# A change to a kernel

A Trainium2 kernel in raw Bass. Each change is traced through the code before it is run; then its result is given, and at the end why.

## The kernel

This version passes the check below. Parts that the changes do not touch are left out, as marked.

~~~python
from contextlib import ExitStack
import concourse.bass as bass
from concourse import mybir
F32 = mybir.dt.float32
F32R = mybir.dt.float32r
BF16 = mybir.dt.bfloat16
I32 = mybir.dt.int32
ALU = mybir.AluOpType
ACT = mybir.ActivationFunctionType
AX_X = mybir.AxisListType.X
P = 128
EPS = 1e-5
TOP_K = 2
RSQRT_C = 0.9185584209116459
RSQRT_K = 0.27141074355784134 * (1 - 1.9e-7)
RSQRT_A1, RSQRT_A0 = -4.253164463819023, 5.291916161234017
RSQRT_B1, RSQRT_B0 = -0.9063260470190041, 1.713536060778617
def xattn_moe_kernel(nc: bass.Bass, x, ctx_kv, g1, be1, mix_w, mix_b, g2, be2, router_w, w1, b1, w2, b2, out):
    B, S, D = x.shape
    SK = ctx_kv.shape[1]
    E, _, F = w1.shape
    T = B * S // P
    TB = S // P
    KC = SK // P
    FC = F // P
    N = B * S
    Q_STEP = S // KC
# ... lines 28 to 35 stand in the diff
    ROWS = NCH + 4
    G1, BE1, G2, BE2 = (slice(NCH + i, NCH + i + 1) for i in range(4))
    x_tok = x.rearrange("b (n p) d -> p (b n) d", p=P)
    x_scale_rows = x.rearrange("b (j s) d -> (b j) s d", s=Q_STEP)[:, 0, :]
    out_tok = out.rearrange("b (n p) d -> p (b n) d", p=P)
# ... lines 41 to 44 left out
    with ExitStack() as stack:
        def sb(name, shape, dt=F32):
            return stack.enter_context(nc.sbuf_tensor(name, shape, dt))
        def sem(name):
            return stack.enter_context(nc.semaphore(name))
        bank = [stack.enter_context(nc.psum_tensor(f"bank{i}", [P, 512], F32)) for i in range(8)]
        kT_ps, prep_ps, scale_ps, qT_ps = [bank[3], bank[4]], bank[0], [bank[1], bank[2]], [bank[5], bank[6]]
# ... lines 52 to 62 stand in the diff
        row_select = sb("row_select", [QR, QR, P])
        xs = sb("xs", [P, T, D])
        xrows = sb("xrows", [QR, D])
        kv = sb("kv", [P, B, KC, D])
        const_rows = sb("const_rows", [ROWS, P])
        const_cols = sb("const_cols", [P, ROWS])
        mixw = sb("mixw", [P, D])
        mixw1 = sb("mixw1", [P, D])
        mixwg = sb("mixwg", [P, D])
        mixwc = sb("mixwc", [P, D])
        be1_wide = sb("be1_wide", [P, P])
        mixb = sb("mixb", [P, D])
        be1_mixed = sb("be1_mixed", [P, D])
        mix_const = sb("mix_const", [P, D])
        routw = sb("routw", [P, E])
        b2s = sb("b2s", [E, D])
        w1s = sb("w1s", [P, E, F])
        w2s = sb("w2s", [P, E, FC, D])
        w1h = sb("w1h", [P, E, F], F32R)
        w1l = sb("w1l", [P, E, F], F32R)
        w2h = sb("w2h", [P, E, FC, D], F32R)
# ... lines 84 to 100 stand in the diff
        kT = sb("kT", [P, B, SK])
        kTs = sb("kTs", [P, B, SK])
        negmax = sb("negmax", [P, T])
        probs = sb("probs", [P, T, SK])
        probsum = sb("probsum", [P, T])
        probrec = sb("probrec", [P, T])
        pT = sb("pT", [P, T, SK])
        x1 = sb("x1", [P, T, D])
        x1T = sb("x1T", [P, T, P])
        x1c = sb("x1c", [P, T, D])
# ... lines 111 to 117 stand in the diff
        n2h = sb("n2h", [P, N], F32R)
        n2l = sb("n2l", [P, N], F32R)
        negtop = sb("negtop", [P, T])
        lshift = sb("lshift", [P, T, E])
        gate = sb("gate", [P, T, 2 * E])
# ... lines 123 to 130 left out
        weight_all = sb("weight_all", [P, E, N])
        hid, y_part, acc = probs, pT[:, 0:2], pT[:, 2]
        hidh = sb("hidh", [P, H_BUFS, N], F32R)
        hidl = sb("hidl", [P, H_BUFS, N], F32R)
        result = sb("result", [P, T, D])
        warm = sb("warm", [P, 1])
        zeros = sb("zeros", [P, 512], BF16)
        xrows_in, x_in, kv_in = sem("xrows_in"), [sem(f"x_in{b}") for b in range(B)], [sem(f"kv_in{b}") for b in range(B)]
        rows_in, mixw_in, mixb_in, routw_in, b2_in = (sem(n) for n in ("rows_in", "mixw_in", "mixb_in", "routw_in", "b2_in"))
        w1_in = [sem(f"w1_in{e}") for e in range(E)]
        w2_in = [sem(f"w2_in{e}") for e in range(E)]
        pool_step, ident_ready, center_ready, select_ready, mixw1_ready, mix_const_ready, warm_set = (
            sem(n) for n in ("pool_step", "ident_ready", "center_ready", "select_ready", "mixw1_ready", "mix_const_ready", "warm_set"))
# ... lines 144 to 158 stand in the diff
        w1h_ready, w2h_ready, w1l_ready, w2l_ready = (sem(n) for n in ("w1h_ready", "w2h_ready", "w1l_ready", "w2l_ready"))
        hid_mm, hid_ready, hidh_ready, hidl_ready, hid_used, y_part_ready, acc_ready = (
            sem(n) for n in ("hid_mm", "hid_ready", "hidh_ready", "hidl_ready", "hid_used", "y_part_ready", "acc_ready"))
        last_y_ready, last_part_ready, acc_tp, resid_acc_ready, last_yT_tp, result_ready, out_done = (
            sem(n) for n in ("last_y_ready", "last_part_ready", "acc_tp", "resid_acc_ready", "last_yT_tp", "result_ready", "out_done"))
# ... lines 164 to 169 stand in the diff
        def _(sp):
            sp.dma_start(xrows[:], x_scale_rows).then_inc(xrows_in, 16)
            for b in range(B):
                sp.dma_start(xs[:, b * TB:(b + 1) * TB], x_tok[:, b * TB:(b + 1) * TB]).then_inc(x_in[b], 16)
            for b in range(B):
                sp.dma_start(kv[:, b], kv_tok[b]).then_inc(kv_in[b], 16)
            sp.dma_start(const_rows[0:NCH, :], b1.rearrange("e (c p) -> (e c) p", p=P)).then_inc(rows_in, 16)
            for i, v in enumerate((g1, be1, g2, be2)):
                sp.dma_start(const_rows[NCH + i:NCH + i + 1, :], v.rearrange("(o d) -> o d", o=1)).then_inc(rows_in, 16)
# ... lines 179 to 196 left out
        def _(pool):
# ... lines 198 to 206 left out
            nc.gpsimd.tensor_scalar(centering[:], ident[:], -1.0 / D, None, ALU.add).then_inc(center_ready, 1)
            pool.wait_ge(mixw_in, 16)
            nc.gpsimd.tensor_tensor(mixw1[:], mixw[:], ident[:], ALU.add).then_inc(mixw1_ready, 1)
            def low_parts(e):
                pool.wait_ge(w1h_ready, e + 1)
                nc.gpsimd.tensor_tensor(w1l[:, e], w1s[:, e], w1h[:, e].bitcast(F32), ALU.subtract).then_inc(w1l_ready, 1)
                pool.wait_ge(w2h_ready, e + 1)
                nc.gpsimd.tensor_tensor(w2l[:, e], w2s[:, e], w2h[:, e].bitcast(F32), ALU.subtract).then_inc(w2l_ready, 1)
            low_parts(0)
# ... lines 216 to 232 stand in the diff
                    pool.wait_ge(y_part_ready, e + 1)
                    pool.wait_ge(acc_ready, e)
                    nc.gpsimd.tensor_tensor(acc, acc, y_part[:, e % 2], ALU.add).then_inc(acc_ready, 1)
        @block.scalar
        def _(act):
            act.wait_ge(warm_set, 1)
            nc.scalar.activation(warm[:], warm[:], ACT.Exp)
            def keys_turned(b):
# ... lines 241 to 250 stand in the diff
                if b == 0:
                    keys_turned(1)
            act.wait_ge(const_tp, 1)
            nc.scalar.copy(const_cols[:], prep_ps[:, 0:ROWS]).then_inc(const_ready, 1)
            act.wait_ge(const_ready, 1)
            act.wait_ge(mixw1_ready, 1)
            nc.scalar.activation(mixwg[:], mixw1[:], ACT.Copy, scale=const_cols[:, G1]).then_inc(mixwg_ready, 1)
            nc.scalar.activation(be1_wide[:], ident[:], ACT.Identity, bias=const_cols[:, BE1], scale=0.0).then_inc(be1_ready, 1)
            def softmax(i):
                act.wait_ge(negmax_ready, i + 1)
                nc.scalar.activation(probs[:, i], score_ps[i][:], ACT.Exp, bias=negmax[:, i:i + 1],
                                     accum_out=probsum[:, i:i + 1]).then_inc(prob_ready, 1)
            def half_pT(i):
                act.wait_ge(pT_tp, i + 1)
                nc.scalar.copy(pT[:, i, 0:256], pT_ps[i][0][:, 0:256]).then_inc(pT_act, 1)
# ... lines 266 to 271 stand in the diff
            act.wait_ge(prep_mm, 1)
            nc.scalar.copy(mixwc[:], prep_ps[:, 0:D]).then_inc(mixwc_ready, 1)
# ... lines 274 to 300 stand in the diff
                    act.wait_ge(hidl_ready, n - H_BUFS + 1)
                nc.scalar.activation(hid[:, n % H_BUFS], hid_ps[n % H_BANKS][:], ACT.Silu,
                                     bias=const_cols[:, n:n + 1]).then_inc(hid_ready, 1)
            def high_part(n):
                act.wait_ge(hid_ready, n + 1)
                if n >= H_BUFS:
                    act.wait_ge(hid_used, n - H_BUFS + 1)
                nc.scalar.copy(hidh[:, n % H_BUFS], hid[:, n % H_BUFS]).then_inc(hidh_ready, 1)
            for n in range(NCH - 1):
# ... lines 310 to 313 left out
            buf = n % H_BUFS
            act.wait_ge(hidl_ready, n - H_BUFS + 1)
            for half in range(2):
# ... lines 317 to 322 left out
                act.wait_ge(hid_ready, n + half + 1)
                nc.scalar.copy(hidh[:, buf, tok(half)], hid[:, buf, tok(half)]).then_inc(hidh_ready, 1)
        @block.vector
        def _(dve):
            steps = [0]
            def step(ins):
                steps[0] += 1
# ... lines 330 to 368 stand in the diff
                dve.wait_ge(w2_in[e], 16)
                nc.vector.tensor_copy(w2h[:, e], w2s[:, e]).then_inc(w2h_ready, 1)
            nc.vector.memset(zeros[:], 0.0).then_inc(zeros_ready, 1)
            nc.vector.memset(warm[:], 0.0).then_inc(warm_set, 1)
            nc.vector.memset(gate[:], -1.0).then_inc(pads_ready, 1)
            step(nc.vector.memset(wanted[:], -1.0))
            step(nc.vector.memset(meanvar[:], 1.0))
            dve.wait_ge(xrows_in, 16)
            step(nc.vector.bn_stats(stats[0:QR, T], xrows[:]))
            for i in range(T):
                dve.wait_ge(x_in[i // TB], 16)
                step(nc.vector.bn_stats(stats[:, i], xs[:, i]))
            settle()
            step(nc.vector.bn_aggr(meanvar[0:QR, T], stats[0:QR, T]))
            for i in range(T):
                step(nc.vector.bn_aggr(meanvar[:, i], stats[:, i]))
# ... lines 385 to 396 stand in the diff
                nc.vector.tensor_tensor(kTs[:, b], kT[:, b], scale_ps[b][:], ALU.mult).then_inc(kTs_ready, 1)
            weight_high(0)
            def row_max(i):
                dve.wait_ge(score_ready, i + 1)
                nc.vector.reduce_max(negmax[:, i:i + 1], score_ps[i][:], AX_X, negate=True).then_inc(negmax_ready, 1)
# ... lines 402 to 404 left out
            def recip_sum(i):
                dve.wait_ge(prob_ready, i + 1)
                step(nc.vector.reciprocal(probrec[:, i:i + 1], probsum[:, i:i + 1]))
            def attended(i):
                settle()
                dve.wait_ge(attn_ready, i + 1)
                nc.vector.scalar_tensor_tensor(out=x1[:, i], in0=attn_ps[i][:, 0:D], scalar=probrec[:, i:i + 1],
                                               in1=xs[:, i], op0=ALU.mult, op1=ALU.add).then_inc(x1_ready, 1)
# ... lines 413 to 491 stand in the diff
                settle()
                step(nc.vector.reciprocal(gate_rec[:], gate_sum[:]))
                step(nc.vector.tensor_copy(wanted[:, :, 0:TOP_K], top8[:, :, 0:TOP_K]))
            def route_pick():
                settle()
                for i in range(T):
                    step(nc.vector.match_replace(gate_rest[:, i], wanted[:, i], gate[:, i], 0.0))
                settle()
                step(nc.vector.tensor_tensor(picked[:], gate[:, :, 0:E], gate_rest[:, :, 0:E], ALU.subtract))
            def route_weights():
# ... lines 502 to 504 left out
            def route_turned():
                dve.wait_ge(weightT_tp, 1)
                nc.vector.tensor_copy(weightT[:], weightT_ps[0:E, :]).then_inc(weightT_ready, 1)
            def low_part(n):
# ... lines 509 to 511 left out
                nc.vector.tensor_tensor(hidl[:, n % H_BUFS], hid[:, n % H_BUFS], hidh[:, n % H_BUFS].bitcast(F32),
                                        ALU.subtract).then_inc(hidl_ready, 1)
            def weigh(e):
                dve.wait_ge(hid_used, (e + 1) * FC)
# ... lines 516 to 540 stand in the diff
            for half in range(2):
                dve.wait_ge(hidh_ready, n + half + 1)
                nc.vector.tensor_tensor(hidl[:, buf, tok(half)], hid[:, buf, tok(half)], hidh[:, buf, tok(half)].bitcast(F32),
                                        ALU.subtract).then_inc(hidl_ready, 1)
            dve.wait_ge(resid_ready, T)
            dve.wait_ge(acc_tp, 1)
            for half in range(2):
                nc.vector.tensor_tensor(flat(resid_acc, half), accT_ps[half][:, 0:S], flat(resid, half),
# ... lines 549 to 560 left out
        def _(pe):
# ... lines 562 to 569 left out
            for b in range(B):
                pe.wait_ge(kv_in[b], 16)
                for j in range(KC):
                    last = turn(kT_ps[b], j, kv[:, b, j])
                last.then_inc(kT_tp, 1)
            pe.wait_ge(qrows_ready, 1)
            pe.wait_ge(select_ready, 1)
            for b in range(B):
                for j in range(KC):
                    last = nc.tensor.matmul(scale_ps[b][:, j * P:(j + 1) * P], row_select[:, b * KC + j], qrows[:],
# ... lines 580 to 589 stand in the diff
            nc.tensor.transpose(prep_ps[:, 0:ROWS], const_rows[:], ident[0:ROWS, 0:ROWS]).then_inc(const_tp, 1)
            def scores(i):
                pe.wait_ge(qT_ready, i // TB + 1)
                pe.wait_ge(kTs_ready, i // TB + 1)
                if i == 1:
                    pe.wait_ge(kT_ready, B)
                nc.tensor.matmul(score_ps[i][:], qT[:, i * P:(i + 1) * P], kTs[:, i // TB], start=True,
# ... lines 597 to 603 left out
            def turn_probs(i):
# ... lines 605 to 609 left out
                for j in range(KC):
                    last = turn(pT_ps[i][j // 2], j % 2, probs[:, i, j * P:(j + 1) * P])
                last.then_inc(pT_tp, 1)
            def attend(i):
                pe.wait_ge(pT_act, i + 1)
                pe.wait_ge(pT_dve, i + 1)
                for j in range(KC):
                    last = nc.tensor.matmul(attn_ps[i][:, 0:D], pT[:, i, j * P:(j + 1) * P], kv[:, i // TB, j],
                                            start=(j == 0), stop=(j == KC - 1))
                last.then_inc(attn_ready, 1)
            def turn_x1(i):
                pe.wait_ge(x1_ready, i + 1)
                turn(x1T_ps[i], 0, x1[:, i]).then_inc(x1T_tp, 1)
            def mix(i):
                pe.wait_ge(x1T_ready, i + 1)
# ... lines 625 to 631 stand in the diff
            prepare_mix()
            scores(2)
            turn_probs(0)
            scores(3)
# ... lines 636 to 644 left out
            attend(3)
            turn_x1(2)
            mix(1)
            turn_x1(3)
# ... lines 649 to 677 stand in the diff
                    three_passes(hid_ps[n % H_BANKS][:], w1h[:, e, w], w1l[:, e, w], n2h[:], n2l[:], True,
                                 True).then_inc(hid_mm, 1)
                    return
                for half in range(2):
                    pe.wait_ge(hid_ready, n + half - H_BANKS + 1)
                    three_passes(hid_ps[(n + half) % H_BANKS][:, 0:S], w1h[:, e, w], w1l[:, e, w], n2h[:, tok(half)],
                                 n2l[:, tok(half)], True, True).then_inc(hid_mm, 1)
            def project(n):
# ... lines 686 to 696 stand in the diff
                    if c == FC - 1:
                        pe.wait_ge(hidl_ready, n + half + 1)
                    last = three_passes(last_y_ps[half][:, 0:S], w2h[:, e, c], w2l[:, e, c], hidh[:, buf, tok(half)],
                                        hidl[:, buf, tok(half)], c == 0, c == FC - 1)
                    if c == FC - 1:
                        last.then_inc(last_y_ready, 1)
                if c < FC - 1:
                    last.then_inc(hid_used, 1)
            def turn_weights():
                pe.wait_ge(weight_ready, 1)
                for i in range(T):
                    last = nc.tensor.transpose(weightT_ps[0:E, i * P:(i + 1) * P], weight[:, i], ident[:])
                last.then_inc(weightT_tp, 1)
            def weighted_b2():
# ... lines 711 to 724 stand in the diff
                last = turn(accT_ps[i // TB], i % TB, acc[:, i * P:(i + 1) * P])
            last.then_inc(acc_tp, 1)
            project(NCH - 1)
            for half in range(2):
                pe.wait_ge(last_part_ready, half + 1)
                for k in range(TB):
                    i = half * TB + k
                    last = turn(last_yT_ps[half], k, y_part[:, (E - 1) % 2, i * P:(i + 1) * P])
# ... lines 733 to 751 left out
~~~

## The check

Each version is built for the chip and then run in the instruction-level simulator with its race detector on. The run must end, and the outputs must be finite and agree with the reference within bounds. A version can fail by a data race, a semaphore race, a deadlock, NaN or inf, wrong values, a read of memory that it has not written, or a refusal by the build. The simulator fills memory that was never written with NaN and refuses most reads of bytes that still belong to an earlier tile. The race detector takes semaphore waits and drains, with what follows from them, as order. Queue order serves between TensorE's matmuls and transposes, except in the row-tile case below; on another engine it does not order a compute instruction's write after an earlier compute instruction's read, whatever the distance. It also counts as data races, when nothing orders them, two engines on one PSUM bank and 32-partition quadrant, reads included; two matmuls from different row tiles of one tiling mode into one bank and quadrant; and two Pool instructions in which different Q7 cores both read or both write the same 16 partitions, the cores being counted from each operand's start partition. A wait on an engine's compute instruction covers its earlier compute instructions. Most reads of SBUF or PSUM bytes last written under another tensor's name are refused, padding included.

## Change 1, to the kernel above

~~~diff
--- before.py
+++ after.py
@@ -28,8 +28,9 @@
     QR = B * KC
     assert D == P and KC == 4 and N == 512 and B == 2
     NCH = E * FC
-    H_BANKS = 3
+    H_BANKS = 4
     H_BUFS = 4
+    Y_BANKS = 3
     LAG = 3
     WARM_START = 10
     WARM_NORMS = 26
@@ -52,11 +53,11 @@
         score_ps = [bank[7], bank[3], bank[4], bank[5]]
         pT_ps = [(bank[1], bank[2]), (bank[6], bank[7]), (bank[3], bank[1]), (bank[4], bank[5])]
         attn_ps = [bank[2], bank[6], bank[3], bank[4]]
-        x1T_ps, mix_ps = [bank[7], bank[1], bank[5], bank[2]], bank[0]
-        n2T_ps, logit_ps = [bank[6], bank[3]], bank[4]
-        hid_ps, y_ps = [bank[5], bank[7], bank[1]], [bank[0], bank[2]]
-        weightT_ps, b2_ps = bank[6], bank[3]
-        last_y_ps, accT_ps, last_yT_ps = [bank[2], bank[3]], [bank[4], bank[6]], [bank[0], bank[5]]
+        x1T_ps, mix_ps = [bank[7], bank[1], bank[5], bank[2]], [bank[0], bank[1]]
+        n2T_ps, logit_ps = [bank[6], bank[3]], [bank[4], bank[2]]
+        hid_ps, y_ps = [bank[5], bank[7], bank[1], bank[6]], [bank[0], bank[2], bank[4]]
+        weightT_ps = b2_ps = bank[3]
+        last_y_ps, accT_ps, last_yT_ps = [bank[2], bank[3]], [bank[4], bank[7]], [bank[0], bank[1]]
         warm_ps = bank[7]
         ident = sb("ident", [P, P])
         centering = sb("centering", [P, P])
@@ -84,17 +85,16 @@
         w2l = sb("w2l", [P, E, FC, D], F32R)
         stats = sb("stats", [P, T + 1, 6])
         meanvar = sb("meanvar", [P, T + 1, 2])
-        var_eps = sb("var_eps", [P, 2 * T])
-        guess = sb("guess", [P, 2 * T])
-        guess_k = sb("guess_k", [P, 2 * T])
-        square = sb("square", [P, 2 * T])
-        ratio = sb("ratio", [P, 2 * T])
-        quad_a = sb("quad_a", [P, 2 * T])
-        quad_b = sb("quad_b", [P, 2 * T])
+        var_eps = sb("var_eps", [P, 4 * T])
+        guess = sb("guess", [P, 4 * T])
+        guess_k = sb("guess_k", [P, 4 * T])
+        square = sb("square", [P, 4 * T])
+        ratio = sb("ratio", [P, 4 * T])
+        quad_a = sb("quad_a", [P, 4 * T])
+        quad_b = sb("quad_b", [P, 4 * T])
         rstd0 = sb("rstd0", [P, T + 1])
         rstd1 = sb("rstd1", [P, 2 * T])
         rstd2 = sb("rstd2", [P, T])
-        xc = sb("xc", [P, T, D])
         qn = sb("qn", [P, T, D])
         qrows = sb("qrows", [QR, D])
         qT = sb("qT", [P, N])
@@ -111,7 +111,7 @@
         z = sb("z", [P, T, D])
         zb = sb("zb", [P, T, D])
         x2 = sb("x2", [P, T, D])
-        x2c, u2 = xc, qn
+        u2 = qn
         resid = sb("resid", [P, T, D])
         resid_acc = sb("resid_acc", [P, T, D])
         n2T = sb("n2T", [P, N])
@@ -144,15 +144,15 @@
         const_tp, const_ready, mixwg_ready, be1_ready, prep_mm, mixwc_ready, be1_mixed_ready = (
             sem(n) for n in ("const_tp", "const_ready", "mixwg_ready", "be1_ready", "prep_mm", "mixwc_ready", "be1_mixed_ready"))
         dve_step, zeros_ready = sem("dve_step"), sem("zeros_ready")
-        kT_tp, kT_ready, rstd0_ready, xc_ready, qrows_ready, scale_mm, kTs_ready, qn_dve, qn_act, qT_tp, qT_ready = (
-            sem(n) for n in ("kT_tp", "kT_ready", "rstd0_ready", "xc_ready", "qrows_ready", "scale_mm", "kTs_ready", "qn_dve",
-                             "qn_act", "qT_tp", "qT_ready"))
+        kT_tp, kT_ready, rstd0_ready, qrows_ready, scale_mm, kTs_ready, qn_ready, qT_tp, qT_ready = (
+            sem(n) for n in ("kT_tp", "kT_ready", "rstd0_ready", "qrows_ready", "scale_mm", "kTs_ready", "qn_ready", "qT_tp",
+                             "qT_ready"))
         score_ready, negmax_ready, prob_ready, pT_tp, pT_act, pT_dve, attn_ready, x1_ready = (
             sem(n) for n in ("score_ready", "negmax_ready", "prob_ready", "pT_tp", "pT_act", "pT_dve", "attn_ready", "x1_ready"))
         x1T_tp, x1T_ready, mix_ready, x1c_ready, rstd1_ready, z_ready, zb_ready, zb_dve, x2_ready = (
             sem(n) for n in ("x1T_tp", "x1T_ready", "mix_ready", "x1c_ready", "rstd1_ready", "z_ready", "zb_ready", "zb_dve", "x2_ready"))
-        x2c_ready, rstd2_ready, u2_dve, u2_act, u2_tp, n2T_ready, n2h_ready, n2l_ready, resid_ready = (
-            sem(n) for n in ("x2c_ready", "rstd2_ready", "u2_dve", "u2_act", "u2_tp", "n2T_ready", "n2h_ready", "n2l_ready", "resid_ready"))
+        rstd2_ready, u2_ready, u2_tp, n2T_ready, n2h_ready, n2l_ready, resid_ready = (
+            sem(n) for n in ("rstd2_ready", "u2_ready", "u2_tp", "n2T_ready", "n2h_ready", "n2l_ready", "resid_ready"))
         logit_ready, lshift_ready, gate_ready, pads_ready, weight_ready, weightT_tp, weightT_ready = (
             sem(n) for n in ("logit_ready", "lshift_ready", "gate_ready", "pads_ready", "weight_ready", "weightT_tp", "weightT_ready"))
         weights_out, spread_in, b2_ready = sem("weights_out"), [sem(f"spread_in{e}") for e in range(E)], sem("b2_ready")
@@ -164,6 +164,8 @@
         block = stack.enter_context(nc.Block())
         def tok(b):
             return slice(b * S, (b + 1) * S)
+        def pair(b):
+            return slice(b * TB, (b + 1) * TB)
         def flat(tile, b):
             return tile[:, b * TB:(b + 1) * TB].rearrange("p t d -> p (t d)")
         @block.sync
@@ -216,17 +218,17 @@
             pool.wait_ge(mixb_in, 16)
             pool.wait_ge(be1_mixed_ready, 1)
             nc.gpsimd.tensor_tensor(mix_const[:], be1_mixed[:], mixb[:], ALU.add).then_inc(mix_const_ready, 1)
+            pool.wait_ge(mix_const_ready, 1)
+            for i in range(TB):
+                pool.wait_ge(z_ready, i + 1)
+                nc.gpsimd.tensor_tensor(zb[:, i], z[:, i], mix_const[:], ALU.add).then_inc(zb_ready, 1)
             low_parts(1)
-            low_parts(2)
-            pool.wait_ge(mix_const_ready, 1)
-            for i in range(TB, T):
-                pool.wait_ge(z_ready, i - TB + 1)
-                nc.gpsimd.tensor_tensor(zb[:, i], z[:, i], mix_const[:], ALU.add).then_inc(zb_ready, 1)
             for i in range(T):
                 pool.wait_ge(x2_ready, i + 1)
                 nc.gpsimd.tensor_tensor(resid[:, i], x1[:, i], x2[:, i], ALU.add).then_inc(resid_ready, 1)
+            low_parts(2)
             low_parts(3)
-            for e in range(E - 2):
+            for e in range(E - 1):
                 if e + 4 < E:
                     low_parts(e + 4)
                 if e:
@@ -241,10 +243,6 @@
                 act.wait_ge(kT_tp, b + 1)
                 nc.scalar.copy(kT[:, b], kT_ps[b][:]).then_inc(kT_ready, 1)
             keys_turned(0)
-            act.wait_ge(rstd0_ready, 1)
-            act.wait_ge(xc_ready, T)
-            for i in range(TB, T):
-                nc.scalar.activation(qn[:, i], xc[:, i], ACT.Copy, scale=rstd0[:, i:i + 1]).then_inc(qn_act, 1)
             for b in range(B):
                 act.wait_ge(qT_tp, b + 1)
                 nc.scalar.copy(qT[:, tok(b)], qT_ps[b][:, 0:S]).then_inc(qT_ready, 1)
@@ -266,6 +264,12 @@
             def x1_turned(i):
                 act.wait_ge(x1T_tp, i + 1)
                 nc.scalar.copy(x1T[:, i], x1T_ps[i][:, 0:P]).then_inc(x1T_ready, 1)
+            def first_high(e):
+                act.wait_ge(w1_in[e], 16)
+                nc.scalar.copy(w1h[:, e], w1s[:, e]).then_inc(w1h_ready, 1)
+            def second_high(e):
+                act.wait_ge(w2_in[e], 16)
+                nc.scalar.copy(w2h[:, e], w2s[:, e]).then_inc(w2h_ready, 1)
             softmax(0)
             softmax(1)
             half_pT(0)
@@ -274,27 +278,31 @@
             nc.scalar.copy(be1_mixed[:], prep_ps[:, D:2 * D]).then_inc(be1_mixed_ready, 1)
             softmax(2)
             half_pT(1)
+            act.wait_ge(w1h_ready, 1)
+            first_high(1)
             softmax(3)
             half_pT(2)
             x1_turned(0)
             half_pT(3)
-            for i in range(1, T):
-                x1_turned(i)
+            x1_turned(1)
+            act.wait_ge(w2h_ready, 1)
+            second_high(1)
             act.wait_ge(rstd1_ready, 1)
-            act.wait_ge(x1c_ready, T)
-            for i in range(TB, T):
-                nc.scalar.activation(z[:, i], x1c[:, i], ACT.Copy, scale=rstd1[:, T + i:T + i + 1]).then_inc(z_ready, 1)
-            act.wait_ge(rstd2_ready, 1)
-            act.wait_ge(x2c_ready, T)
-            for i in range(TB, T):
-                nc.scalar.activation(u2[:, i], x2c[:, i], ACT.Copy, scale=rstd2[:, i:i + 1]).then_inc(u2_act, 1)
+            act.wait_ge(x1c_ready, TB)
+            x1_turned(2)
+            for i in range(TB):
+                nc.scalar.activation(z[:, i], x1c[:, i], ACT.Copy, scale=rstd1[:, TB + i:TB + i + 1]).then_inc(z_ready, 1)
+            x1_turned(3)
+            for e in (2, 3):
+                first_high(e)
+                second_high(e)
+            act.wait_ge(pads_ready, 1)
             for b in range(B):
                 act.wait_ge(u2_tp, b + 1)
                 nc.scalar.activation(n2T[:, tok(b)], n2T_ps[b][:, 0:S], ACT.Identity, bias=const_cols[:, BE2],
                                      scale=const_cols[:, G2]).then_inc(n2T_ready, 1)
-            act.wait_ge(lshift_ready, 1)
-            act.wait_ge(pads_ready, 1)
-            nc.scalar.activation(gate[:, :, 0:E], lshift[:], ACT.Exp).then_inc(gate_ready, 1)
+                act.wait_ge(lshift_ready, b + 1)
+                nc.scalar.activation(gate[:, pair(b), 0:E], lshift[:, pair(b)], ACT.Exp).then_inc(gate_ready, 1)
             def silu(n):
                 act.wait_ge(hid_mm, n + 1)
                 if n >= H_BUFS:
@@ -330,39 +338,41 @@
                 ins.then_inc(dve_step, 1)
             def settle():
                 dve.wait_ge(dve_step, steps[0])
-            def rsqrt(y, done, fillers):
-                n = y.shape[1]
-                v, g, gk, sq, r = var_eps[:, 0:n], guess[:, 0:n], guess_k[:, 0:n], square[:, 0:n], ratio[:, 0:n]
-                qa, qb = quad_a[:, 0:n], quad_b[:, 0:n]
-                fillers = list(fillers)
-                def fill(count):
-                    for _ in range(min(count, len(fillers))):
-                        fillers.pop(0)()
-                step(nc.vector.tensor_scalar(g.bitcast(I32), v.bitcast(I32), 1, 0x7FFFFFFF, ALU.logical_shift_right,
-                                             ALU.bitwise_xor))
-                fill(1)
-                settle()
-                step(nc.vector.scalar_tensor_tensor(out=sq, in0=g, scalar=2.0 ** -66, in1=g, op0=ALU.mult, op1=ALU.mult))
-                step(nc.vector.tensor_scalar(gk, g, RSQRT_K * RSQRT_C ** 0.5 * 2.0 ** -65.5, None, ALU.mult))
-                fill(1)
-                settle()
-                step(nc.vector.scalar_tensor_tensor(out=r, in0=sq, scalar=RSQRT_C * 2.0 ** -65, in1=v, op0=ALU.mult,
-                                                    op1=ALU.mult))
-                fill(1)
-                settle()
-                step(nc.vector.scalar_tensor_tensor(out=qb, in0=r, scalar=RSQRT_B1, in1=r, op0=ALU.add, op1=ALU.mult))
-                step(nc.vector.scalar_tensor_tensor(out=qa, in0=r, scalar=RSQRT_A1, in1=r, op0=ALU.add, op1=ALU.mult))
-                fill(1)
-                settle()
-                step(nc.vector.scalar_tensor_tensor(out=qb, in0=qb, scalar=RSQRT_B0, in1=gk, op0=ALU.add, op1=ALU.mult))
-                fill(len(fillers))
-                settle()
-                nc.vector.scalar_tensor_tensor(out=y, in0=qa, scalar=RSQRT_A0, in1=qb, op0=ALU.add,
+            last_step = {}
+            def norm_step(cols, *instructions):
+                for ins in instructions:
+                    step(ins)
+                last_step[cols.start] = steps[0]
+            def after_last(cols):
+                dve.wait_ge(dve_step, last_step[cols.start])
+            def seed(c):
+                after_last(c)
+                norm_step(c, nc.vector.tensor_scalar(guess[:, c].bitcast(I32), var_eps[:, c].bitcast(I32), 1, 0x7FFFFFFF,
+                                                     ALU.logical_shift_right, ALU.bitwise_xor))
+            def squares(c):
+                after_last(c)
+                norm_step(c, nc.vector.scalar_tensor_tensor(out=square[:, c], in0=guess[:, c], scalar=2.0 ** -66,
+                                                            in1=guess[:, c], op0=ALU.mult, op1=ALU.mult))
+                norm_step(c, nc.vector.tensor_scalar(guess_k[:, c], guess[:, c], RSQRT_K * RSQRT_C ** 0.5 * 2.0 ** -65.5,
+                                                     None, ALU.mult))
+            def ratios(c):
+                after_last(c)
+                norm_step(c, nc.vector.scalar_tensor_tensor(out=ratio[:, c], in0=square[:, c], scalar=RSQRT_C * 2.0 ** -65,
+                                                            in1=var_eps[:, c], op0=ALU.mult, op1=ALU.mult))
+            def quadratics(c):
+                after_last(c)
+                norm_step(c, nc.vector.scalar_tensor_tensor(out=quad_b[:, c], in0=ratio[:, c], scalar=RSQRT_B1,
+                                                            in1=ratio[:, c], op0=ALU.add, op1=ALU.mult))
+                norm_step(c, nc.vector.scalar_tensor_tensor(out=quad_a[:, c], in0=ratio[:, c], scalar=RSQRT_A1,
+                                                            in1=ratio[:, c], op0=ALU.add, op1=ALU.mult))
+            def second_factor(c):
+                after_last(c)
+                norm_step(c, nc.vector.scalar_tensor_tensor(out=quad_b[:, c], in0=quad_b[:, c], scalar=RSQRT_B0,
+                                                            in1=guess_k[:, c], op0=ALU.add, op1=ALU.mult))
+            def finish(c, y, done):
+                after_last(c)
+                nc.vector.scalar_tensor_tensor(out=y, in0=quad_a[:, c], scalar=RSQRT_A0, in1=quad_b[:, c], op0=ALU.add,
                                                op1=ALU.mult).then_inc(done, 1)
-                dve.wait_ge(done, 1)
-            def centered(dst, src, done):
-                return [lambda i=i: nc.vector.tensor_scalar(dst[:, i], src[:, i], meanvar[:, i, 0:1], None,
-                                                            ALU.subtract).then_inc(done, 1) for i in range(T)]
             def weight_high(e):
                 dve.wait_ge(w1_in[e], 16)
                 nc.vector.tensor_copy(w1h[:, e], w1s[:, e]).then_inc(w1h_ready, 1)
@@ -385,12 +395,20 @@
             settle()
             step(nc.vector.tensor_scalar(var_eps[:, 0:T + 1], meanvar[:, :, 1], EPS, None, ALU.add))
             settle()
-            rsqrt(rstd0[:], rstd0_ready, centered(xc, xs, xc_ready))
+            norm0 = slice(0, T + 1)
+            last_step[norm0.start] = steps[0]
+            seed(norm0)
+            squares(norm0)
+            ratios(norm0)
+            quadratics(norm0)
+            second_factor(norm0)
+            finish(norm0, rstd0[:], rstd0_ready)
+            dve.wait_ge(rstd0_ready, 1)
             nc.vector.tensor_scalar(qrows[:], xrows[:], meanvar[0:QR, T, 0:1], rstd0[0:QR, T:T + 1], ALU.subtract,
                                     ALU.mult).then_inc(qrows_ready, 1)
-            dve.wait_ge(xc_ready, T)
-            for i in range(TB):
-                nc.vector.tensor_scalar(qn[:, i], xc[:, i], rstd0[:, i:i + 1], None, ALU.mult).then_inc(qn_dve, 1)
+            for i in range(T):
+                nc.vector.tensor_scalar(qn[:, i], xs[:, i], meanvar[:, i, 0:1], rstd0[:, i:i + 1], ALU.subtract,
+                                        ALU.mult).then_inc(qn_ready, 1)
             for b in range(B):
                 dve.wait_ge(kT_ready, b + 1)
                 dve.wait_ge(scale_mm, b + 1)
@@ -413,79 +431,144 @@
             def x1_stats(i):
                 dve.wait_ge(x1_ready, i + 1)
                 step(nc.vector.bn_stats(stats[:, i], x1[:, i]))
+            norm1 = [slice(b * 2 * TB, (b + 1) * 2 * TB) for b in range(B)]
+            norm2 = [slice(2 * T + b * TB, 2 * T + (b + 1) * TB) for b in range(B)]
+            def aggregate(c, b):
+                settle()
+                for i in range(b * TB, (b + 1) * TB):
+                    step(nc.vector.bn_aggr(meanvar[:, i], stats[:, i]))
+                last_step[c.start] = steps[0]
+            def variances1(b):
+                c = norm1[b]
+                after_last(c)
+                norm_step(c, nc.vector.tensor_scalar(var_eps[:, c.start:c.start + TB], meanvar[:, pair(b), 1], 1.0 + EPS,
+                                                     EPS * EPS, ALU.mult, ALU.add))
+                norm_step(c, nc.vector.tensor_scalar(var_eps[:, c.start + TB:c.stop], meanvar[:, pair(b), 1], EPS, None,
+                                                     ALU.add))
+            def variances2(b):
+                c = norm2[b]
+                after_last(c)
+                norm_step(c, nc.vector.tensor_scalar(var_eps[:, c], meanvar[:, pair(b), 1], EPS, None, ALU.add))
+            def center_x1(i):
+                nc.vector.tensor_scalar(x1c[:, i], x1[:, i], meanvar[:, i, 0:1], None, ALU.subtract).then_inc(x1c_ready, 1)
+            def make_zb(i):
+                if i == TB:
+                    dve.wait_ge(rstd1_ready, 2)
+                    dve.wait_ge(x1c_ready, T)
+                    dve.wait_ge(mix_const_ready, 1)
+                c = norm1[i // TB].start + TB + i % TB
+                nc.vector.scalar_tensor_tensor(out=zb[:, i], in0=x1c[:, i], scalar=rstd1[:, c:c + 1], in1=mix_const[:],
+                                               op0=ALU.mult, op1=ALU.add).then_inc(zb_dve, 1)
+            def make_x2(i):
+                dve.wait_ge(mix_ready, (i // TB + 1) * TB)
+                if i < TB:
+                    dve.wait_ge(rstd1_ready, 1)
+                    dve.wait_ge(zb_ready, i + 1)
+                else:
+                    dve.wait_ge(zb_dve, i - TB + 1)
+                b, k = i // TB, i % TB
+                c = norm1[b].start + k
+                nc.vector.scalar_tensor_tensor(out=x2[:, i], in0=mix_ps[b][:, k * D:(k + 1) * D], scalar=rstd1[:, c:c + 1],
+                                               in1=zb[:, i], op0=ALU.mult, op1=ALU.add).then_inc(x2_ready, 1)
+            def x2_stats(i):
+                dve.wait_ge(x2_ready, i + 1)
+                step(nc.vector.bn_stats(stats[:, i], x2[:, i]))
+            def make_u2(i):
+                dve.wait_ge(rstd2_ready, i // TB + 1)
+                nc.vector.tensor_scalar(u2[:, i], x2[:, i], meanvar[:, i, 0:1], rstd2[:, i:i + 1], ALU.subtract,
+                                        ALU.mult).then_inc(u2_ready, 1)
+            def n2_high(b):
+                dve.wait_ge(n2T_ready, b + 1)
+                nc.vector.tensor_copy(n2h[:, tok(b)], n2T[:, tok(b)]).then_inc(n2h_ready, 1)
+            def n2_low(b):
+                dve.wait_ge(n2h_ready, b + 1)
+                nc.vector.tensor_tensor(n2l[:, tok(b)], n2T[:, tok(b)], n2h[:, tok(b)].bitcast(F32),
+                                        ALU.subtract).then_inc(n2l_ready, 1)
+            def route_shift(b):
+                logits = logit_ps[b][:, 0:TB * E].rearrange("p (t e) -> p t e", e=E)
+                dve.wait_ge(logit_ready, b + 1)
+                step(nc.vector.reduce_max(negtop[:, pair(b)], logits, AX_X, negate=True))
+                settle()
+                nc.vector.tensor_tensor(lshift[:, pair(b)], logits, negtop[:, pair(b)].unsqueeze(2).broadcast_to([P, TB, E]),
+                                        ALU.add).then_inc(lshift_ready, 1)
             row_max(0)
             row_max(1)
-            weight_high(1)
-            weight_high(2)
+            row_max(2)
             half_pT(0)
             recip_sum(0)
-            row_max(2)
+            row_max(3)
             half_pT(1)
             recip_sum(1)
             attended(0)
-            row_max(3)
             half_pT(2)
             recip_sum(2)
             attended(1)
             x1_stats(0)
+            x1_stats(1)
             half_pT(3)
+            aggregate(norm1[0], 0)
             recip_sum(3)
-            x1_stats(1)
+            variances1(0)
             attended(2)
+            seed(norm1[0])
+            center_x1(0)
+            squares(norm1[0])
             x1_stats(2)
+            ratios(norm1[0])
+            center_x1(1)
+            quadratics(norm1[0])
             attended(3)
+            second_factor(norm1[0])
             x1_stats(3)
-            settle()
-            for i in range(T):
-                step(nc.vector.bn_aggr(meanvar[:, i], stats[:, i]))
-            settle()
-            step(nc.vector.tensor_scalar(var_eps[:, 0:T], meanvar[:, 0:T, 1], 1.0 + EPS, EPS * EPS, ALU.mult, ALU.add))
-            step(nc.vector.tensor_scalar(var_eps[:, T:2 * T], meanvar[:, 0:T, 1], EPS, None, ALU.add))
-            settle()
-            rsqrt(rstd1[:], rstd1_ready, centered(x1c, x1, x1c_ready))
-            dve.wait_ge(x1c_ready, T)
-            dve.wait_ge(mix_const_ready, 1)
-            for i in range(TB):
-                nc.vector.scalar_tensor_tensor(out=zb[:, i], in0=x1c[:, i], scalar=rstd1[:, T + i:T + i + 1],
-                                               in1=mix_const[:], op0=ALU.mult, op1=ALU.add).then_inc(zb_dve, 1)
-            dve.wait_ge(mix_ready, T)
-            for i in range(T):
-                if i < TB:
-                    dve.wait_ge(zb_dve, i + 1)
-                else:
-                    dve.wait_ge(zb_ready, i - TB + 1)
-                nc.vector.scalar_tensor_tensor(out=x2[:, i], in0=mix_ps[:, i * D:(i + 1) * D], scalar=rstd1[:, i:i + 1],
-                                               in1=zb[:, i], op0=ALU.mult, op1=ALU.add).then_inc(x2_ready, 1)
-                if i:
-                    dve.wait_ge(x2_ready, i)
-                    step(nc.vector.bn_stats(stats[:, i - 1], x2[:, i - 1]))
-            dve.wait_ge(x2_ready, T)
-            step(nc.vector.bn_stats(stats[:, T - 1], x2[:, T - 1]))
-            settle()
-            for i in range(T):
-                step(nc.vector.bn_aggr(meanvar[:, i], stats[:, i]))
-            settle()
-            step(nc.vector.tensor_scalar(var_eps[:, 0:T], meanvar[:, 0:T, 1], EPS, None, ALU.add))
-            settle()
-            rsqrt(rstd2[:], rstd2_ready, centered(x2c, x2, x2c_ready))
-            dve.wait_ge(x2c_ready, T)
-            for i in range(TB):
-                nc.vector.tensor_scalar(u2[:, i], x2c[:, i], rstd2[:, i:i + 1], None, ALU.mult).then_inc(u2_dve, 1)
-            for b in range(B):
-                dve.wait_ge(n2T_ready, b + 1)
-                nc.vector.tensor_copy(n2h[:, tok(b)], n2T[:, tok(b)]).then_inc(n2h_ready, 1)
-                dve.wait_ge(n2h_ready, b + 1)
-                nc.vector.tensor_tensor(n2l[:, tok(b)], n2T[:, tok(b)], n2h[:, tok(b)].bitcast(F32),
-                                        ALU.subtract).then_inc(n2l_ready, 1)
-            dve.wait_ge(logit_ready, T)
-            logits = logit_ps[:, 0:T * E].rearrange("p (t e) -> p t e", e=E)
-            step(nc.vector.reduce_max(negtop[:], logits, AX_X, negate=True))
-            settle()
-            nc.vector.tensor_tensor(lshift[:], logits, negtop[:].unsqueeze(2).broadcast_to([P, T, E]),
-                                    ALU.add).then_inc(lshift_ready, 1)
-            weight_high(3)
+            finish(norm1[0], rstd1[:, norm1[0]], rstd1_ready)
+            aggregate(norm1[1], 1)
+            variances1(1)
+            center_x1(2)
+            seed(norm1[1])
+            center_x1(3)
+            squares(norm1[1])
+            make_x2(0)
+            ratios(norm1[1])
+            make_x2(1)
+            quadratics(norm1[1])
+            x2_stats(0)
+            second_factor(norm1[1])
+            x2_stats(1)
+            finish(norm1[1], rstd1[:, norm1[1]], rstd1_ready)
+            aggregate(norm2[0], 0)
+            make_zb(2)
+            make_zb(3)
+            variances2(0)
+            make_x2(2)
+            seed(norm2[0])
+            make_x2(3)
+            squares(norm2[0])
+            x2_stats(2)
+            ratios(norm2[0])
+            x2_stats(3)
+            quadratics(norm2[0])
+            aggregate(norm2[1], 1)
+            second_factor(norm2[0])
+            variances2(1)
+            finish(norm2[0], rstd2[:, pair(0)], rstd2_ready)
+            seed(norm2[1])
+            make_u2(0)
+            squares(norm2[1])
+            make_u2(1)
+            ratios(norm2[1])
+            quadratics(norm2[1])
+            second_factor(norm2[1])
+            finish(norm2[1], rstd2[:, pair(1)], rstd2_ready)
+            make_u2(2)
+            make_u2(3)
+            n2_high(0)
+            n2_low(0)
+            route_shift(0)
+            n2_high(1)
+            n2_low(1)
+            route_shift(1)
             def route_sums():
-                dve.wait_ge(gate_ready, 1)
+                dve.wait_ge(gate_ready, B)
                 step(nc.vector.reduce_sum(gate_sum[:], gate[:, :, 0:E], AX_X))
                 for i in range(T):
                     step(nc.vector.max(top8[:, i], gate[:, i, 0:E]))
@@ -516,25 +599,22 @@
                 dve.wait_ge(spread_in[e], 16)
                 if e >= 3:
                     dve.wait_ge(acc_ready, e - 1)
-                nc.vector.tensor_tensor(y_part[:, e % 2], y_ps[e % 2][:], weight_all[:, e], ALU.mult).then_inc(y_part_ready, 1)
+                nc.vector.tensor_tensor(y_part[:, e % 2], y_ps[e % Y_BANKS][:], weight_all[:, e], ALU.mult).then_inc(y_part_ready, 1)
                 if e == 0:
                     dve.wait_ge(b2_ready, 1)
                     dve.wait_ge(y_part_ready, 1)
                     nc.vector.tensor_tensor(acc, b2_ps[:], y_part[:, 0], ALU.add).then_inc(acc_ready, 1)
-                if e == E - 2:
-                    dve.wait_ge(acc_ready, e)
-                    dve.wait_ge(y_part_ready, e + 1)
-                    nc.vector.tensor_tensor(acc, acc, y_part[:, e % 2], ALU.add).then_inc(acc_ready, 1)
-            routing = {0: route_sums, 1: route_pick, 2: route_weights, 5: route_turned}
+            routing = {0: route_sums, 1: route_pick, 2: route_weights, 4: route_turned}
+            weighing = {e * FC + FC + LAG - 1: e for e in range(1, E - 2)}
+            weighing.update({2 * FC + 1: 0, (E - 1) * FC: E - 2})
             for n in range(NCH - 1):
                 low_part(n)
                 if n in routing:
                     routing[n]()
-                if n % FC == 1 and n // FC + 4 < E:
+                if n % FC == 3 and n // FC + 4 < E:
                     weight_high(n // FC + 4)
-                if n >= 2 * FC and n % FC == 0:
-                    weigh(n // FC - 2)
-            weigh(E - 2)
+                if n in weighing:
+                    weigh(weighing[n])
             n = NCH - 1
             buf = n % H_BUFS
             dve.wait_ge(hid_used, n - H_BUFS + 1)
@@ -580,10 +660,7 @@
                                             start=True, stop=True)
                 last.then_inc(scale_mm, 1)
                 for k in range(TB):
-                    if b == 0:
-                        pe.wait_ge(qn_dve, k + 1)
-                    else:
-                        pe.wait_ge(qn_act, k + 1)
+                    pe.wait_ge(qn_ready, b * TB + k + 1)
                     last = turn(qT_ps[b], k, qn[:, b * TB + k])
                 last.then_inc(qT_tp, 1)
             pe.wait_ge(rows_in, 80)
@@ -625,7 +702,7 @@
                 if i == 0:
                     pe.wait_ge(mixwc_ready, 1)
                     pe.wait_ge(be1_mixed_ready, 1)
-                nc.tensor.matmul(mix_ps[:, i * D:(i + 1) * D], x1T[:, i], mixwc[:], start=True,
+                nc.tensor.matmul(mix_ps[i // TB][:, (i % TB) * D:(i % TB + 1) * D], x1T[:, i], mixwc[:], start=True,
                                  stop=True).then_inc(mix_ready, 1)
             scores(0)
             scores(1)
@@ -649,29 +726,40 @@
             mix(2)
             mix(3)
             keep_warm(WARM_NORMS)
-            for b in range(B):
+            def turn_u2(b):
                 for k in range(TB):
-                    if b == 0:
-                        pe.wait_ge(u2_dve, k + 1)
-                    else:
-                        pe.wait_ge(u2_act, k + 1)
+                    pe.wait_ge(u2_ready, b * TB + k + 1)
                     last = turn(n2T_ps[b], k, u2[:, b * TB + k])
                 last.then_inc(u2_tp, 1)
-            pe.wait_ge(routw_in, 16)
-            for i in range(T):
-                pe.wait_ge(n2T_ready, i // TB + 1)
-                nc.tensor.matmul(logit_ps[:, i * E:(i + 1) * E], n2T[:, i * P:(i + 1) * P], routw[:], start=True,
-                                 stop=True).then_inc(logit_ready, 1)
+            def logits(b):
+                if b == 0:
+                    pe.wait_ge(routw_in, 16)
+                pe.wait_ge(n2T_ready, b + 1)
+                for k in range(TB):
+                    i = b * TB + k
+                    last = nc.tensor.matmul(logit_ps[b][:, k * E:(k + 1) * E], n2T[:, i * P:(i + 1) * P], routw[:],
+                                            start=True, stop=True)
+                last.then_inc(logit_ready, 1)
             def three_passes(ps, high, low, moving_high, moving_low, start, stop):
                 nc.tensor.matmul(ps, high, moving_high, start=start, stop=False)
                 nc.tensor.matmul(ps, low, moving_high, start=False, stop=False)
                 return nc.tensor.matmul(ps, high, moving_low, start=False, stop=stop)
+            def early_hidden(n, b):
+                high, low, half = w1h[:, 0, n * P:(n + 1) * P], w1l[:, 0, n * P:(n + 1) * P], hid_ps[n][:, tok(b)]
+                if n == 0:
+                    pe.wait_ge(n2h_ready, b + 1)
+                    if b == 0:
+                        pe.wait_ge(w1l_ready, 1)
+                nc.tensor.matmul(half, high, n2h[:, tok(b)], start=True, stop=False)
+                nc.tensor.matmul(half, low, n2h[:, tok(b)], start=False, stop=False)
+                if n == 0:
+                    pe.wait_ge(n2l_ready, b + 1)
+                last = nc.tensor.matmul(half, high, n2l[:, tok(b)], start=False, stop=True)
+                if b == B - 1:
+                    last.then_inc(hid_mm, 1)
             def hidden(n):
                 e, w = n // FC, slice((n % FC) * P, (n % FC + 1) * P)
-                if n == 0:
-                    pe.wait_ge(n2l_ready, B)
-                if n >= H_BANKS:
-                    pe.wait_ge(hid_ready, n - H_BANKS + 1)
+                pe.wait_ge(hid_ready, n - H_BANKS + 1)
                 if n % FC == 0:
                     pe.wait_ge(w1l_ready, e + 1)
                 if n < NCH - 1:
@@ -686,11 +774,11 @@
                 e, c, buf = n // FC, n % FC, n % H_BUFS
                 if c == 0:
                     pe.wait_ge(w2l_ready, e + 1)
-                    if e >= 2:
-                        pe.wait_ge(y_part_ready, e - 1)
+                    if e >= Y_BANKS:
+                        pe.wait_ge(y_part_ready, e - Y_BANKS + 1)
                 pe.wait_ge(hidl_ready, n + 1)
                 if e < E - 1:
-                    three_passes(y_ps[e % 2][:], w2h[:, e, c], w2l[:, e, c], hidh[:, buf], hidl[:, buf], c == 0,
+                    three_passes(y_ps[e % Y_BANKS][:], w2h[:, e, c], w2l[:, e, c], hidh[:, buf], hidl[:, buf], c == 0,
                                  c == FC - 1).then_inc(hid_used, 1)
                     return
                 for half in range(2):
@@ -711,14 +799,24 @@
                 pe.wait_ge(weightT_ready, 1)
                 pe.wait_ge(b2_in, 16)
                 nc.tensor.matmul(b2_ps[:], b2s[:], weightT[:], start=True, stop=True).then_inc(b2_ready, 1)
-            for n in range(NCH + LAG - 1):
+            turn_u2(0)
+            logits(0)
+            turn_u2(1)
+            early_hidden(0, 0)
+            early_hidden(1, 0)
+            logits(1)
+            early_hidden(2, 0)
+            early_hidden(3, 0)
+            for n in range(H_BANKS):
+                early_hidden(n, 1)
+            project(H_BANKS - 1 - LAG)
+            for n in range(H_BANKS, NCH + LAG - 1):
                 if n < NCH:
                     hidden(n)
-                if n >= LAG:
-                    project(n - LAG)
+                project(n - LAG)
                 if n == LAG + 2:
                     turn_weights()
-                if n == LAG + 3:
+                if n == LAG + 5:
                     weighted_b2()
             pe.wait_ge(acc_ready, E - 1)
             for i in range(T):
~~~

### Trace

1. Hunk by hunk.
- H_BANKS goes 3 to 4 and Y_BANKS=3 is new.
- The bank table changes: mix_ps is [0,1], logit_ps [4,2], hid_ps [5,7,1,6], y_ps [0,2,4]. weightT and b2 are both 3, last_y [2,3], accT [4,7], last_yT [0,1].
- The norm scratch is widened to 4T columns, xc is dropped and u2=qn.
- Semaphores: xc_ready, x2c_ready and the split qn/u2 pairs go, and qn_ready and u2_ready come. pair(b) is new.
- Pool: zb is made for tokens 0 and 1 instead of 2 and 3, low_parts is reordered, and acc runs to range(E-1).
- ACT: it drops qn and u2, makes z for 0 and 1, makes high parts for e=1..3, and runs gate per pair.
- DVE: the rsqrt is staged per column slice and interleaved. Weigh positions change.
- PE: u2, logits and hidden are split by half. The projection uses 3 banks.

2. Sizes. D=P=128, N=512, B=2, T=4 and TB=2 follow from the printed lines. E and FC are not printed; `n % FC == 3` and max over 0:E suit FC=4 and E=8, so NCH=32. Growth is seven tiles times 32 bytes or so, less 2 KiB for xc, so space is no issue.

3. Removed names. xc, x2c, qn_dve, qn_act, u2_dve and u2_act: every printed use is replaced. qn is now `xs - meanvar`, times rstd0, with two [P,1] fp32 scalars. `dve.wait_ge(rstd0_ready, 1)` stands before it, and the same wait covers meanvar.

4. Staged rsqrt on DVE. Could last_step point at the wrong write? The keys are 0 (norm0, then norm1[0]), 4, 8 and 10. aggregate resets key 0 before variances1(0) uses it. In each stage after_last waits for that slice's previous step: seed reads var_eps, squares reads guess, ratios reads square, quadratics reads ratio. second_factor rereads quad_b and guess_k, and finish reads quad_a and quad_b. Each is waited. norm0 used columns 0:5, which overlaps norm1[1] at column 4; the settle calls in between cover that reuse.

5. meanvar reuse. aggregate(norm2[0], 0) overwrites meanvar[:,0:2], which center_x1(0) and (1) read with no step of their own. settle there waits for x2_stats(1), a later DVE instruction, and so covers them. aggregate(norm2[1], 1) comes after x2_stats(3), likewise past center_x1(2) and (3). The first aggregate also follows the qn reads, by way of the recip_sum and x1_stats steps.

6. rstd1 columns. variances1(b) puts the composite variance at c.start..+TB and var+EPS at +TB. ACT's z(0) uses column 2 and z(1) column 3. make_zb(2) uses 4+2+0=6 and make_x2(2) uses 4. These match the old roles. var_eps[:, 8:10] and [:, 10:12] fit in 16 columns, and rstd2 takes pair(b).

7. Cross-engine cycle in the norm. make_x2(0) waits for mix_ready 2 and zb_ready 1. zb(0) needs z_ready 1, which needs ACT past rstd1_ready 1, x1c_ready 2 and x1_turned(2). That last one needs x1T_tp 3, which PE issues after attend(3), before mix(1). mix(1) needs x1T_ready 2, which ACT has given before its rstd1 wait. finish(norm1[0]) needs only attended(3). There is no cycle. Pool reaches zb after low_parts(0) and mix_const, and besides SP's loads these need only DVE's weight_high(0) and be1_mixed.

8. row_max(2) before half_pT(0). PE runs scores(2) before turn_probs(0), and scores(3) right after it. row_max(3) waits for score 4 after recip_sum(0). ACT gives mixwg before its softmaxes, so prepare_mix is not blocked. The waits at lines 597-609 are left out and unchanged.

9. w1h_ready and w2h_ready now rise from two engines. Can a count be met by the wrong one? ACT waits for w1h_ready 1 before first_high(1), and for w2h_ready 1 before second_high(1). ACT's 2..4 are in its own order. DVE's weight_high(4), at n=3, comes after low_part(3), which waited on ACT's hidh_ready, so after all ACT high parts. The order is fixed.

10. Early banks. mix(2) writes bank 1, last held by x1T_ps[1]; its wait x1T_ready 3 covers that read. logits(0) writes bank 4 (attn 3): x1_ready 4 was waited by turn_x1(3). logits(1) writes bank 2 (x1T 3): mix(3) waited for x1T_ready 4. early_hidden(2,0) writes bank 1, which make_x2(2) and (3) read: turn_u2(1) waited for u2_ready 4, later on DVE. early_hidden(3,0) writes bank 6, whose n2T read is covered by logits(0)'s n2T_ready 1.

11. Accumulation flags. early_hidden(n,0) finishes its three passes before early_hidden(n,1) starts in the same bank. The second start clears the bank's bits, not its data (the Trainium skill, PSUM page), and half 0 receives no further add. hid_mm rises once per n, at b=1, so ACT reads only whole banks.

12. PE, ACT and DVE around the halves. ACT's b=0 trip waits for lshift_ready 1, and DVE's route_shift(0) waits for logit_ready 1. PE issues that before turn_u2(1). Then n2T(1), n2_high(1), logits(1) and route_shift(1) follow. early_hidden(0,0) waits for n2h 1, w1l 1 and n2l 1; the b=1 trip waits for 2. gate_ready gets two increments and route_sums waits for B.

13. Main loop. project(0) is called before n=4; the loop then gives project(1)..project(30) for n=4..33. hidden(4) waits for hid_ready 1, which frees bank 5. The last chunk: half 0 goes to hid_ps[3] with hid_ready 28, and half 1 to hid_ps[0] with hid_ready 29. Both match the last readers, 27 and 28.

14. Routing. route_turned at DVE n=4 waits for weightT_tp, issued after PE trip 5, which needs hidl_ready 3 and weight_ready from DVE n=2. That is no cycle. weighted_b2 overwrites the same bank 3 only after weightT_ready 1. weigh(0) at n=9 needs b2_ready from PE trip 8, which needs hidl_ready 6.

15. Weighing. The places are 9, 10, 14, 18, 22, 26, 28 for e=0..6. weigh(1) at 10 needs hid_used 8, that is PE trip 10 with hidl_ready 8. weigh(6) at 28 needs project(27), so hidl_ready 28, which low_part(27) gave. project(12) waits for y_part_ready 1. e=7 waits for 5, so weigh(4) has read bank 2 and b2 in bank 3 has been read.

16. y_part[:,0] in weigh(2) against the DVE acc read in weigh(0), with no acc_ready wait for e=2. weigh(2) waits for hid_used 12, project(11) waited for hidl_ready 12, and low_part(11) is later on DVE than that read. Ordered. Pool's acc totals 1+6=7=E-1, as PE waits.

17. Tail banks. accT on bank 4 follows weigh(5), through acc_ready 7. accT on bank 7 follows silu(29), and last_yT on bank 1 follows silu(30), both through hidl_ready 31. last_yT on bank 0 follows weigh(6). Lines 549-560 are left out, but the last y_part write should follow the acc_tp wait printed before them.

18. u2 over qn: PE's qT transposes precede the scores, and DVE waited for score_ready. ACT's copy into an F32R tile has a printed precedent in hidh, and the low part subtracts whatever was rounded.

19. Weighing up: no fault stands. The riskiest new access is early_hidden(2,0) into bank 1 after DVE's reads of mix_ps[1], closed by `pe.wait_ge(u2_ready, b * TB + k + 1)`. The forecast is a pass, with some doubt left for the unseen lines.

Verdict before the run: it passes the check (chance of passing: 86 in 100).

### Result

The version passed the check.

## Why change 1 passed

A near version failed with a data race:

~~~text
PsumBankConflict: PSUM bank conflict (core 0): DVE READ(bank0) and the earlier PE WRITE(bank0) both use PSUM bank 0, partitions 0-31, and nothing orders them: the earlier instruction is PE instruction #74 and engine DVE is only synchronized with PE instructions through #73.
Prior Instruction I-965 :  PE Matmult wait:S[x1T_ready]>=2 out=[dt.float32@bank0_set+128:[[512, 128], [1, 128]]] in=[dt.float32@mixwc_set:[[128, 128], [1, 128]], dt.float32@x1T_set+128:[[512, 128], [1, 128]]] start_tensor_calc=True stop_tensor_calc=True tile_size=(128, 128) tile_position=(0, 0)  update:S[mix_ready]++1
[cut]
~~~

From that version to this one:

~~~diff
--- before.py
+++ after.py
@@ -461,5 +461,5 @@
                                                op0=ALU.mult, op1=ALU.add).then_inc(zb_dve, 1)
             def make_x2(i):
-                dve.wait_ge(mix_ready, i + 1)
+                dve.wait_ge(mix_ready, (i // TB + 1) * TB)
                 if i < TB:
                     dve.wait_ge(rstd1_ready, 1)
~~~

The easiest place to break was the wait in `make_x2`. `mix_ps[i // TB]` puts `mix(0)` and `mix(1)` in bank 0, and `mix(2)` and `mix(3)` in bank 1. `make_x2(0)` reads only columns 0:128, but the checker and the Trainium skill's PSUM page both count bank and quadrant, not columns.

`dve.wait_ge(mix_ready, (i // TB + 1) * TB)` gives 2 for tokens 0 and 1, and 4 for tokens 2 and 3. Both matmuls of a bank are therefore complete before DVE reads it.

The near version waited for `i + 1`, so `make_x2(0)` needed only `mix(0)`. Its message names a PE write with `wait:S[x1T_ready]>=2` and `out=[dt.float32@bank0_set+128`, which is `mix(1)`. DVE was synchronized only through PE #73, while that write was #74. The DVE read is cut from the message; it is likely `make_x2(0)`, since `make_x2(1)` already waited for 2.

The kernel before the change kept all four products in bank 0 and was protected by `dve.wait_ge(mix_ready, T)`. By the skill page, a real overlap of this kind raises `PSUM_COLLISION` and can give wrong data. Neither version was run on a chip.

The trace in hindsight. The forecast was right. Step 7 came nearest: it recorded that "make_x2(0) waits for mix_ready 2", but used the count only to rule out a cycle. It never said that this 2 keeps `mix(1)` out of bank 0 during the read, and step 19 named `early_hidden(2,0)` as the riskiest access instead.

Recounted and holding: the weighing places 9, 10, 14, 18, 22, 26 and 28, the acc total of 7, and hid_ready 28 and 29. Step 2 inferred FC and E, step 14 took `weight_ready` from lines left out, and step 17 guessed at 549-560. The pass settles that guess for the simulator only.

To carry over. When per-token waits are loosened and several matmul outputs share a PSUM bank, check that each reader waits for the last matmul written to that bank before the read, not only for the one whose columns it reads.
